# A change to a kernel

A Trainium2 kernel in raw Bass for eight cores. Each change is traced through the code before it is run; then its result is given, and at the end why.

## The inputs

From the reference program:

~~~python
kernel_name = 'mk_conv_preact_d4_conv_nchw1024_r4_341577'
~~~

The reference program's inputs, by name, type and shape, before any split over the cores:

~~~text
x: float32 [16, 256, 32, 32]
L0_conv_W: float32 [8, 32, 288]
L0_conv_b: float32 [8, 32]
L1_conv_weight: float32 [256, 256]
L1_conv_bias: float32 [256, 1]
L2_conv_w_qkv: float32 [768, 256]
L2_conv_w_lin: float32 [256, 256, 1, 1]
L2_conv_b_lin: float32 [256]
L3_conv_w_qkv: float32 [768, 256]
L3_conv_w_lin: float32 [256, 256, 1, 1]
L3_conv_b_lin: float32 [256]
~~~

## The kernel

This version passes the check below.

~~~python
from collections import namedtuple
from contextlib import ExitStack
import concourse.bass as bass
import numpy as np
from concourse import mybir
F32 = mybir.dt.float32
ALU = mybir.AluOpType
ACT = mybir.ActivationFunctionType
AX = mybir.AxisListType
CORES = 8
P = 128
ALL_B, C, HH, WW = 16, 256, 32, 32
B = ALL_B // CORES
N = HH * WW
CH = C // P
GN_EPS = 1e-5
CG = 32
GH = P // CG
K = 3
TAPS = K * K
PADW = WW + K - 1
ROWS = 16
PART = ROWS + K - 1
PIECES = CH * 2
HEADS, D = 16, 16
I = D // 2
TOK4 = N // C
SCALE = D ** -0.5
BANK = 512
U = C // P
Q, KEY = 0, 1
SQ = 32
TB = P // SQ
S = SQ // TB
TL = 2
TH = SQ // TL
A, Bs = 0, 1
EVENTS = [("conv0", 0), ("conv1", 0), ("conv0", 1), ("conv1", 1), (A, 0), (A, 1)]
EV = {e: i for i, e in enumerate(EVENTS)}
Tile = namedtuple("Tile", "layer batch j t")
TILES = [Tile(layer, b, j, (layer * B + b) * TOK4 + j) for layer in (A, Bs) for b in range(B) for j in range(TOK4)]
LAST = len(TILES) - 1
LAYER = B * TOK4
E_HALVES = ((D // 2, D), (0, D // 2))
ZEROS = 6
def tile(t):
    return TILES[t] if 0 <= t <= LAST else None
def quadrant(g, q):
    return g ^ (q // 2 | q % 2 << 1)
def ends(t):
    return t and t.layer == A and t.j == TOK4 - 1
def late_input(t):
    return t and t.layer == Bs and t.j == 0
def build(nc, xr, x, w0, w1, b1, wq, wl, bl, rope, y):
    ctx = ExitStack()
    with ctx:
        def sb(name, shape):
            return ctx.enter_context(nc.sbuf_tensor(name, shape, F32))
        def sem(name):
            return ctx.enter_context(nc.semaphore(name))
        X = sb("X", [P, B, CH, N])
        rope_sb = sb("rope_sb", [P, 2, TOK4, U, 2, D])
        b1_sb = sb("b1_sb", [P, CH])
        bl_sb = sb("bl_sb", [P, 2, CH])
        w0_sb = sb("w0_sb", [P, PIECES, TAPS + 1, CG])
        ones = sb("ones", [P, BANK])
        w1_sb = sb("w1_sb", [P, CH, C])
        wq_sb = sb("wq_sb", [P, 2, CH, 3 * C])
        wl_sb = sb("wl_sb", [P, 2, CH, C])
        ne = len(EVENTS)
        bn6 = sb("bn6", [P, ne, CH, TOK4, 6])
        stats = sb("stats", [P, ne, 2, SQ])
        folded = sb("folded", [P, ne, 3, SQ])
        group_mv = sb("group_mv", [P, ne, 2, TB])
        group_ve = sb("group_ve", [P, ne, TB])
        group_neg = sb("group_neg", [P, ne, TB])
        mhalf = sb("mhalf", [P, TB])
        group_norm = sb("group_norm", [P, ne, 2, TB])
        norm = sb("norm", [P, ne, 2, SQ])
        XR = [sb(f"XR{b}", [P, PIECES, PART, PADW]) for b in range(B)]
        x_bn6 = sb("x_bn6", [P, B, PIECES, 6])
        x_stats = sb("x_stats", [P, B, 2, 2, SQ])
        x_folded = sb("x_folded", [P, B, 2, 3, SQ])
        x_group_mv = sb("x_group_mv", [P, B, 2, TB])
        x_group_ve = sb("x_group_ve", [P, B, TB])
        x_group_neg = sb("x_group_neg", [P, B, TB])
        x_group_norm = sb("x_group_norm", [P, B, 2, TB])
        x_norm = sb("x_norm", [P, B, 2, 2, SQ])
        TS = sb("TS", [P, CH, N])
        XN = [sb(f"XN{b}", [P, CH, N]) for b in range(B)]
        RA, RB = ([[sb(f"{n}{w}{i}", [P, U, C]) for i in range(2)] for w in (Q, KEY)] for n in ("RA", "RB"))
        E = [sb(f"E{i}", [P, U, C]) for i in range(2)]
        peak = sb("peak", [P, 2, 2, U, HEADS])
        total, rtotal = (sb(n, [P, 2, U, HEADS]) for n in ("total", "rtotal"))
        o_rtotal = sb("o_rtotal", [P, 2, U * HEADS])
        KZ = [sb(f"KZ{i}", [P, D, U + 1, HEADS]) for i in range(2)]
        QZ = [sb(f"QZ{i}", [P, HEADS, U + 1, D]) for i in range(2)]
        KT = [sb(f"KT{i}", [P, TH, U * D, TL]) for i in range(2)]
        QT = [sb(f"QT{i}", [P, TH, U * HEADS, TL]) for i in range(2)]
        VT = [sb(f"VT{i}", [P, TH, D, TL]) for i in range(2)]
        o_sums = [sb(f"o_sums{i}", [P, D + 1, U * HEADS]) for i in range(2)]
        o_sb = [sb(f"o_sb{i}", [P, D, U, HEADS]) for i in range(2)]
        lin_sb = [sb(f"lin_sb{i}", [P, CH, C]) for i in range(2)]
        last_x = sb("last_x", [P, CH, C])
        V4 = sb("V4", [P, TB, TH, D, TL])
        C4 = sb("C4", [P, TB, TH, D + 1, TL])
        pairs = [ctx.enter_context(nc.psum_tensor(f"pair{i}", [P, U * BANK], F32)) for i in range(4)]
        banks = [pair[:, c * BANK:(c + 1) * BANK] for pair in pairs for c in range(2)]
        CV = [pairs[b * CH:(b + 1) * CH] for b in range(B)]
        L1 = [[(0, banks[0]), (BANK, banks[1]), (N, banks[2]), (N + BANK, banks[3][:, 0:C]), (N + BANK + C, banks[5][:, 0:C])],
              [(n * BANK, banks[4 + n]) for n in range(4)]]
        L1_ALL = [len(L1[0]), len(L1[0]) + len(L1[1])]
        QB, CT, SPARE, W = banks[2:6]
        OT = pairs[3]
        W_HALVES = (W, banks[0])
        q_bank = [SPARE if late_input(t) else QB for t in TILES]
        KV = pairs[0][:].rearrange("p (u w n) -> p u w n", u=U, w=2)
        xr_loaded = [[sem(f"xr_loaded{b}{q}") for q in range(PIECES)] for b in range(B)]
        x_loaded = [[sem(f"x_loaded{b}{m}") for m in range(CH)] for b in range(B)]
        w0_loaded, w1_loaded = sem("w0_loaded"), sem("w1_loaded")
        attn_loaded = [sem(f"attn_loaded{layer}") for layer in (A, Bs)]
        ones_done, half_done, counts_done, zeros_done = sem("ones_done"), sem("half_done"), sem("counts_done"), sem("zeros_done")
        x_bn_done, x_aggr_done, x_fold_done, x_mv_done = sem("x_bn_done"), sem("x_aggr_done"), sem("x_fold_done"), sem("x_mv_done")
        x_ve_done, x_neg_done, x_rstd_done, x_shift_done = sem("x_ve_done"), sem("x_neg_done"), sem("x_rstd_done"), sem("x_shift_done")
        x_norm_ready, x_normed_act, x_normed_dve = sem("x_norm_ready"), sem("x_normed_act"), sem("x_normed_dve")
        taps_done = sem("taps_done")
        ts_done = [sem(f"ts_done{m}") for m in range(CH)]
        res_done, res_pool = sem("res_done"), sem("res_pool")
        bn_done = [sem(f"bn_done{e}") for e in range(ne)]
        aggr_done, fold_done, mv_done = sem("aggr_done"), sem("fold_done"), sem("mv_done")
        ve_done, neg_done, rstd_done, shift_done, norm_ready = sem("ve_done"), sem("neg_done"), sem("rstd_done"), sem("shift_done"), sem("norm_ready")
        xn1_done, l1_done, l1_sum = sem("xn1_done"), sem("l1_done"), sem("l1_sum")
        xn_done, kv_done, q_done = sem("xn_done"), sem("kv_done"), sem("q_done")
        rot_done = (sem("rotq_done"), sem("rotk_done"))
        vt_done, v4_done = sem("vt_done"), sem("v4_done")
        add_done = (sem("addq_done"), sem("addk_done"))
        peak_done = (sem("peakq_done"), sem("peakk_done"))
        sub_done = (sem("subq_done"), sem("subk_done"))
        exp_done = (sem("expq_done"), sem("expk_done"))
        sum_done, rsum_done, div_done = sem("sum_done"), sem("rsum_done"), sem("div_done")
        o_turned, o_rsum = sem("o_turned"), sem("o_rsum")
        kt_done, qt_done = sem("kt_done"), sem("qt_done")
        ctx_half, ctx_sum, ctx_done, o_sum, o_done = sem("ctx_half"), sem("ctx_sum"), sem("ctx_done"), sem("o_sum"), sem("o_done")
        lin_done, w_done, out_done, last_out = sem("lin_done"), sem("w_done"), sem("out_done"), sem("last_out")
        last_x_done = sem("last_x_done")
        stored = [sem(f"stored{i}") for i in range(2)]
        block = ctx.enter_context(nc.Block())
        def quads(a):
            return a.rearrange("p (e g j) -> p e g j", g=TB, j=TOK4)
        def natural(a):
            return a.rearrange("p (e j g) -> p e g j", g=TB, j=TOK4)
        @block.sync
        def _(sp):
            def load_x(b, m):
                sp.dma_start(X[:, b, m, :], x[b, m * P:(m + 1) * P, :]).then_inc(x_loaded[b][m], 16)
            def after_tap(b, tap):
                sp.wait_ge(taps_done, b * (TAPS + 1) + tap + 1)
            def load_pieces(b):
                for q in range(PIECES):
                    sp.dma_start(XR[b][:, q].rearrange("p r c -> p (r c)"), xr[b, :, q, :]).then_inc(xr_loaded[b][q], 16)
            load_pieces(0)
            sp.dma_start(w0_sb[:], w0).then_inc(w0_loaded, 16)
            load_pieces(1)
            sp.wait_ge(x_norm_ready, 1)
            load_x(0, 0)
            after_tap(0, 1)
            load_x(0, 1)
            after_tap(0, 4)
            sp.dma_start(w1_sb[:], w1).then_inc(w1_loaded, 16)
            sp.dma_start(b1_sb[:], b1).then_inc(w1_loaded, 16)
            after_tap(0, 6)
            load_x(1, 0)
            after_tap(0, 9)
            load_x(1, 1)
            for m in range(CH):
                after_tap(1, 2 + 2 * m)
                sp.dma_start(wq_sb[:, A, m], wq[:, A, m]).then_inc(attn_loaded[A], 16)
            after_tap(1, 6)
            sp.dma_start(rope_sb[:], rope).then_inc(attn_loaded[A], 16)
            after_tap(1, 8)
            sp.dma_start(wl_sb[:, A], wl[:, A]).then_inc(attn_loaded[A], 16)
            sp.dma_start(bl_sb[:], bl).then_inc(attn_loaded[A], 16)
            sp.wait_ge(kv_done, 1)
            sp.dma_start(wq_sb[:, Bs], wq[:, Bs]).then_inc(attn_loaded[Bs], 16)
            sp.dma_start(wl_sb[:, Bs], wl[:, Bs]).then_inc(attn_loaded[Bs], 16)
            for t in TILES[:LAST]:
                if t.layer == Bs:
                    sp.wait_ge(out_done, t.t + 1)
                    sp.dma_start(y[t.batch, :, t.j * C:(t.j + 1) * C].rearrange("(m p) n -> p m n", p=P),
                                 lin_sb[t.t % 2][:]).then_inc(stored[t.t % 2], 16)
            t = TILES[LAST]
            for n, (a, b) in enumerate(E_HALVES):
                sp.wait_ge(last_out, n + 1)
                sp.dma_start(y[t.batch, :, t.j * C + a * HEADS:t.j * C + b * HEADS].rearrange("(m p) n -> p m n", p=P),
                             lin_sb[LAST % 2][:, :, a * HEADS:b * HEADS]).then_inc(stored[LAST % 2], 16)
            for i in range(2):
                sp.wait_ge(stored[i], 16 * (B * TOK4 // 2 + (len(E_HALVES) - 1) * (i == LAST % 2)))
        @block.tensor
        def _(pe):
            def grouped(b):
                pe.wait_ge(x_normed_act, (b + 1) * 2)
                pe.wait_ge(x_normed_dve, (b + 1) * 2)
                pe.wait_ge(w0_loaded, 16)
                for tap in range(TAPS + 1):
                    kh, kw = divmod(tap, K)
                    for q in range(PIECES):
                        m, c = divmod(q, 2)
                        for g in range(GH):
                            r = quadrant(g, q)
                            rows = slice(r * CG, (r + 1) * CG)
                            image = XR[b][rows, q, kh:kh + ROWS, kw:kw + WW] if tap < TAPS else ones[rows, :]
                            last = pe.matmul(CV[b][m][g * CG:(g + 1) * CG, c * BANK:(c + 1) * BANK], w0_sb[rows, q, tap, :],
                                             image, start=tap == 0, stop=tap == TAPS, tile_position=(r * CG, g * CG))
                    last.then_inc(taps_done, 1)
            def pointwise(b):
                for m in range(CH):
                    pe.wait_ge(ts_done[m], b + 1)
                for at, out in L1[b]:
                    mo, n = divmod(at, N)
                    if at == N + BANK + C:
                        pe.wait_ge(ts_done[0], B)
                        pe.wait_ge(ts_done[1], B)
                    for k in range(CH):
                        pe.wait_ge(xn1_done, b * CH + k + 1)
                        last = pe.matmul(out, w1_sb[:, k, mo * P:(mo + 1) * P],
                                         XN[b][:, k, n:n + out.shape[1]], start=k == 0, stop=k == CH - 1)
                    last.then_inc(l1_done, 1)
            def keep_clock(n, bank=SPARE):
                for _ in range(n):
                    pe.matmul(bank, ones[:, 0:P], ones[:], start=True, stop=True)
            pe.wait_ge(ones_done, 1)
            pe.wait_ge(xr_loaded[0][2], 16)
            keep_clock(6)
            for b in range(B):
                grouped(b)
            pe.wait_ge(w1_loaded, 32)
            pointwise(0)
            keep_clock(6)
            def q(t):
                if late_input(t):
                    pe.wait_ge(rot_done[KEY], t.t - 1)
                    keep_clock(2)
                pe.wait_ge(xn_done, t.t + 1)
                if t.t and not late_input(t):
                    pe.wait_ge(rot_done[Q], t.t)
                for u in range(U):
                    for k in range(CH):
                        tokens = XN[t.batch][:, k, t.j * C + u * P:t.j * C + (u + 1) * P].rearrange("p (r g) -> p g r", g=TB)
                        for g in range(TB):
                            last = pe.matmul(q_bank[t.t][g * SQ:(g + 1) * SQ, u * C:(u + 1) * C], tokens[:, g],
                                             wq_sb[:, t.layer, k, 0:C], start=k == 0, stop=k == CH - 1,
                                             tile_position=(0, g * SQ))
                last.then_inc(q_done, 1)
            def kv(t):
                pe.wait_ge(xn_done, t.t + 1)
                if t.t:
                    pe.wait_ge(rot_done[KEY], t.t)
                    pe.wait_ge(vt_done, t.t)
                for u in range(U):
                    for k in range(CH):
                        last = pe.matmul(pairs[0][:, u * BANK:(u + 1) * BANK],
                                         XN[t.batch][:, k, t.j * C + u * P:t.j * C + (u + 1) * P],
                                         wq_sb[:, t.layer, k, C:3 * C], start=k == 0, stop=k == CH - 1)
                last.then_inc(kv_done, 1)
            def context(t):
                if t.t:
                    pe.wait_ge(ctx_done, t.t)
                pe.wait_ge(v4_done, t.t + 1)
                pe.wait_ge(kt_done, t.t + 1)
                for s in range(S):
                    for cg in range(TB):
                        tok = s * TB + cg
                        out = CT[cg * SQ:(cg + 1) * SQ, s * TB * D:(s + 1) * TB * D].rearrange("p (b e) -> p b e", b=TB)
                        last = pe.matmul(out, KT[t.t % 2][:, tok // TL, :, tok % TL], V4[:, :, tok // TL, :, tok % TL],
                                         start=True, stop=True, tile_position=(0, cg * SQ))
                last.then_inc(ctx_sum, 1)
            def attend(t):
                if t.t:
                    pe.wait_ge(o_turned, t.t)
                else:
                    pe.wait_ge(l1_sum, L1_ALL[1])
                pe.wait_ge(qt_done, t.t + 1)
                pe.wait_ge(ctx_done, t.t + 1)
                if t.t == LAST:
                    pe.wait_ge(ctx_half, 1)
                for s in range(S):
                    for tb in range(TB):
                        tok = tb * S + s
                        at = s // (S // 2) * BANK + s % (S // 2) * TB * (D + 1)
                        out = OT[tb * SQ:(tb + 1) * SQ, at:at + TB * (D + 1)].rearrange("p (b e) -> p b e", b=TB)
                        last = pe.matmul(out, QT[t.t % 2][:, tok // TL, :, tok % TL], C4[:, :, tok // TL, :, tok % TL],
                                         start=True, stop=True, tile_position=(0, tb * SQ))
                last.then_inc(o_sum, 1)
            def linear(t):
                if t.t:
                    pe.wait_ge(w_done, t.t)
                pe.wait_ge(o_done, t.t + 1)
                for m in range(CH):
                    for u in range(U):
                        last = pe.matmul(W[:, m * C:(m + 1) * C], wl_sb[:, t.layer, u, m * P:(m + 1) * P],
                                         o_sb[t.t % 2][:, :, u, :], start=u == 0, stop=u == U - 1)
                last.then_inc(lin_done, 1)
            pe.wait_ge(attn_loaded[A], 16 * 5)
            first, second, third = TILES[0:3]
            kv(first)
            q(first)
            pointwise(1)
            kv(second)
            context(first)
            q(second)
            kv(third)
            attend(first)
            q(third)
            pe.wait_ge(attn_loaded[Bs], 16 * 2)
            for t in TILES[1:]:
                n2, p = tile(t.t + 2), tile(t.t - 1)
                context(t)
                linear(p)
                if t.t == LAST - 1:
                    keep_clock(2)
                if n2:
                    q(n2)
                attend(t)
                if t.t == LAST - 1:
                    keep_clock(3)
                elif t.t == LAST:
                    keep_clock(2)
                if n2:
                    kv(n2)
            def last_linear():
                t = TILES[LAST]
                pe.wait_ge(w_done, LAST)
                for n, (a, b) in enumerate(E_HALVES):
                    pe.wait_ge(o_done, LAST + 1 + n)
                    for m in range(CH):
                        for u in range(U):
                            last = pe.matmul(W_HALVES[n][:, m * P:(m + 1) * P], wl_sb[:, t.layer, u, m * P:(m + 1) * P],
                                             o_sb[LAST % 2][:, a:b, u, :], start=u == 0, stop=u == U - 1)
                    last.then_inc(lin_done, 1)
            last_linear()
        @block.scalar
        def _(act):
            def normalize_pieces(b):
                act.wait_ge(x_norm_ready, b + 1)
                for q in range(2):
                    m, c = divmod(q, 2)
                    inside = XR[b][:, q, 1 - c:1 - c + ROWS + 1, 1:1 + WW]
                    act.activation(inside, inside, ACT.Identity, bias=x_norm[:, b, c, 1, m:m + 1],
                                   scale=x_norm[:, b, c, 0, m:m + 1]).then_inc(x_normed_act, 1)
            def normalize(e, b, dst, src, m):
                return act.activation(dst, src, ACT.Identity, bias=norm[:, e, 1, m:m + 1], scale=norm[:, e, 0, m:m + 1])
            def pointwise_input(b):
                act.wait_ge(norm_ready, EV["conv0", b] + 1)
                for m in range(CH):
                    normalize(EV["conv0", b], b, XN[b][:, m, :], X[:, b, m, :], m).then_inc(xn1_done, 1)
            act.wait_ge(zeros_done, ZEROS)
            act.wait_ge(ones_done, 1)
            for g in range(TB):
                rows = slice(g * SQ, (g + 1) * SQ)
                act.activation(C4[rows, g, :, D, :], ones[rows, 0:SQ].rearrange("p (a b) -> p a b", b=TL), ACT.Copy)
            for b in range(B):
                normalize_pieces(b)
            pointwise_input(0)
            def attention_input(t):
                if t.layer == A:
                    act.wait_ge(l1_done, L1_ALL[t.batch])
                    e = EV["conv1", t.batch]
                else:
                    act.wait_ge(kv_done, t.t - LAYER + 1)
                    act.wait_ge(q_done, t.t - LAYER + 1)
                    e = EV[A, t.batch]
                act.wait_ge(norm_ready, e + 1)
                for m in range(CH):
                    last = normalize(e, t.batch, XN[t.batch][:, m, t.j * C:(t.j + 1) * C].rearrange("p (c g) -> p c g", g=TB),
                                     X[:, t.batch, m, :].rearrange("p (c j g) -> p j c g", j=TOK4, g=TB)[:, t.j], m)
                last.then_inc(xn_done, 1)
            def exp(t, w):
                act.wait_ge(sub_done[w], t.t + 1)
                if w == Q:
                    if t.t >= 2:
                        act.wait_ge(qt_done, t.t - 1)
                    out = QZ[t.t % 2][:, :, 0:U + 1:2, :].rearrange("p m u n -> p u m n")
                    act.activation(out, RA[w][t.t % 2][:].rearrange("p u (m n) -> p u m n", n=D), ACT.Exp).then_inc(exp_done[w], 1)
                else:
                    act.activation(E[t.t % 2][:], RA[w][t.t % 2][:], ACT.Exp).then_inc(exp_done[w], 1)
            def spread_v(t, squares):
                if squares[0] == 0:
                    if t.t:
                        act.wait_ge(ctx_sum, t.t)
                    act.wait_ge(vt_done, t.t + 1)
                for tb in squares:
                    rows = slice(tb * SQ, (tb + 1) * SQ)
                    last = act.activation(V4[rows, tb], VT[t.t % 2][rows], ACT.Copy)
                if squares[-1] == TB - 1:
                    last.then_inc(v4_done, 1)
            def spread_context(t):
                if t.t:
                    act.wait_ge(o_sum, t.t)
                act.wait_ge(ctx_sum, t.t + 1)
                for cg in range(TB if t.t < LAST else TB // 2):
                    rows = slice(cg * SQ, (cg + 1) * SQ)
                    last = act.activation(C4[rows, cg, :, 0:D].rearrange("p a e b -> p a b e"),
                                          CT[rows, :].rearrange("p (s b e) -> p b s e", s=S, b=TB),
                                          ACT.Copy, scale=SCALE)
                last.then_inc(ctx_done, 1)
            def leave_linear(t):
                if t.t >= 2:
                    act.wait_ge(out_done, t.t - 1)
                if t.t >= B * TOK4 + 2:
                    act.wait_ge(stored[t.t % 2], 16 * ((t.t - B * TOK4) // 2))
                act.wait_ge(lin_done, t.t + 1)
                for m in range(CH):
                    last = act.activation(lin_sb[t.t % 2][:, m, :], W[:, m * C:(m + 1) * C], ACT.Identity,
                                          bias=bl_sb[:, t.layer, m:m + 1])
                last.then_inc(w_done, 1)
            def soften(t):
                spread_v(t, (0, 1))
                exp(t, KEY)
                spread_v(t, (2, 3))
                exp(t, Q)
            for t in TILES[0:2]:
                attention_input(t)
            pointwise_input(1)
            for t in TILES[2:TOK4]:
                attention_input(t)
            act.wait_ge(zeros_done, ZEROS)
            act.wait_ge(attn_loaded[A], 16 * 5)
            soften(TILES[0])
            for t in TILES:
                n1, n2, n3, p = tile(t.t + 1), tile(t.t + 2), tile(t.t + 3), tile(t.t - 1)
                spread_context(t)
                if late_input(n2):
                    attention_input(n2)
                if n1:
                    soften(n1)
                if p:
                    leave_linear(p)
                if n3 and t.t and not late_input(n3):
                    attention_input(n3)
        @block.vector
        def _(dve):
            def gn_fold(e):
                counts = (TOK4, TOK4) if EVENTS[e][0] == A else (2, 3) if EVENTS[e] == ("conv1", 0) else (2, 2)
                dve.wait_ge(bn_done[e], sum(counts))
                for m in range(CH):
                    last = dve.bn_aggr(stats[:, e, :, m], bn6[:, e, m, 0:counts[m], :])
                last.then_inc(aggr_done, 1)
                dve.wait_ge(aggr_done, e + 1)
                dve.transpose(folded[:, e, 1:3], stats[:, e]).then_inc(fold_done, 1)
                dve.wait_ge(fold_done, e + 1)
                for g in range(TB):
                    last = dve.bn_aggr(group_mv[:, e, :, g], folded[:, e, :, g * 8:(g + 1) * 8].rearrange("p s c -> p c s"))
                last.then_inc(mv_done, 1)
                dve.wait_ge(mv_done, e + 1)
                dve.tensor_scalar(group_ve[:, e], group_mv[:, e, 1], GN_EPS, None, ALU.add).then_inc(ve_done, 1)
                dve.tensor_scalar(group_neg[:, e], group_mv[:, e, 0], -1.0, None, ALU.mult).then_inc(neg_done, 1)
            def gn_end(e):
                dve.wait_ge(shift_done, e + 1)
                dve.transpose(norm[:, e], group_norm[:, e].unsqueeze(3).to_broadcast([P, 2, TB, 8])).then_inc(norm_ready, 1)
            def gn(e):
                gn_fold(e)
                gn_end(e)
            def half_stats(e, b, m, c):
                dve.bn_stats(bn6[:, e, m, c, :], X[:, b, m, c * BANK:(c + 1) * BANK]).then_inc(bn_done[e], 1)
            low, high = slice(0, P // 2), slice(P // 2, P)
            swapped = ((low, high), (high, low))
            def x_fold(b):
                for q in range(PIECES):
                    m, c = divmod(q, 2)
                    dve.wait_ge(xr_loaded[b][q], 16)
                    dve.bn_stats(x_bn6[:, b, q, :], XR[b][:, q, 1:1 + ROWS, 1:1 + WW]).then_inc(x_bn_done, 1)
                    dve.wait_ge(x_bn_done, PIECES * b + q + 1)
                    dve.bn_aggr(x_stats[:, b, c, :, m], x_bn6[:, b, q:q + 1, :]).then_inc(x_aggr_done, 1)
                dve.wait_ge(x_aggr_done, PIECES * (b + 1))
                dve.transpose(x_folded[:, b, 0, 1:3], x_stats[:, b, 0])
                for here, there in swapped:
                    last = dve.transpose(x_folded[here, b, 1, 1:3], x_stats[there, b, 1])
                last.then_inc(x_fold_done, 1)
                dve.wait_ge(x_fold_done, b + 1)
                for g in range(TB):
                    last = dve.bn_aggr(x_group_mv[:, b, :, g],
                                       x_folded[:, b, :, :, g * 8:(g + 1) * 8].rearrange("p k s c -> p k c s"))
                last.then_inc(x_mv_done, 1)
                dve.wait_ge(x_mv_done, b + 1)
                dve.tensor_scalar(x_group_ve[:, b], x_group_mv[:, b, 1], GN_EPS, None, ALU.add).then_inc(x_ve_done, 1)
                dve.tensor_scalar(x_group_neg[:, b], x_group_mv[:, b, 0], -1.0, None, ALU.mult).then_inc(x_neg_done, 1)
            def x_gn_end(b):
                dve.wait_ge(x_shift_done, b + 1)
                dve.transpose(x_norm[:, b, 0], x_group_norm[:, b].unsqueeze(3).to_broadcast([P, 2, TB, 8]))
                for here, there in swapped:
                    last = dve.transpose(x_norm[there, b, 1], x_group_norm[here, b].unsqueeze(3).to_broadcast([P // 2, 2, TB, 8]))
                last.then_inc(x_norm_ready, 1)
            def normalize_pieces(b):
                dve.wait_ge(x_norm_ready, b + 1)
                for q in range(2, PIECES):
                    m, c = divmod(q, 2)
                    inside = XR[b][:, q, 1 - c:1 - c + ROWS + 1, 1:1 + WW]
                    dve.tensor_scalar(inside, inside, x_norm[:, b, c, 0, m:m + 1], x_norm[:, b, c, 1, m:m + 1],
                                      ALU.mult, ALU.add).then_inc(x_normed_dve, 1)
            def trade(b, m):
                if b:
                    dve.wait_ge(res_done, m + 1)
                dve.wait_ge(taps_done, (b + 1) * (TAPS + 1))
                dve.transpose(TS[:, m, :].rearrange("p (w o) -> p w o", w=WW),
                              CV[b][m][:].rearrange("p (h w) -> p w h", h=HH)).then_inc(ts_done[m], 1)
            def add_traded(b, m):
                dve.wait_ge(ts_done[m], b + 1)
                dve.wait_ge(x_loaded[b][m], 16)
                dve.tensor_tensor(X[:, b, m, :], X[:, b, m, :], TS[:, m, :], ALU.add).then_inc(res_done, 1)
            def conv0_stats(b, m):
                if b and m == 0:
                    dve.wait_ge(res_pool, 1)
                else:
                    dve.wait_ge(res_done, b + m + 1)
                for c in range(2):
                    half_stats(EV["conv0", b], b, m, c)
            def pointwise_sum(b, q):
                at, out = L1[b][q]
                m, n = divmod(at, N)
                now = X[:, b, m, n:n + out.shape[1]]
                dve.wait_ge(l1_done, b * L1_ALL[0] + q + 1)
                dve.scalar_tensor_tensor(out=now, in0=out, scalar=b1_sb[:, m:m + 1], in1=now,
                                         op0=ALU.add, op1=ALU.add).then_inc(l1_sum, 1)
            def pointwise_stats(b, q):
                at, out = L1[b][q]
                m, n = divmod(at, N)
                dve.wait_ge(l1_sum, b * L1_ALL[0] + q + 1)
                dve.bn_stats(bn6[:, EV["conv1", b], m, q - 2 * m, :], X[:, b, m, n:n + out.shape[1]]).then_inc(bn_done[EV["conv1", b]], 1)
            dve.wait_ge(counts_done, 3)
            for b in range(B):
                x_fold(b)
                x_gn_end(b)
                normalize_pieces(b)
            for m in range(CH):
                trade(0, m)
            for m in range(CH):
                add_traded(0, m)
            for m in range(CH):
                conv0_stats(0, m)
            gn(EV["conv0", 0])
            for m in range(CH):
                trade(1, m)
            def rotate(t, w):
                src = q_bank[t.t].rearrange("p (u n) -> p u n", u=U) if w == Q else KV[:, :, 0, :]
                ra, rb = RA[w][t.t % 2][:], RB[w][t.t % 2][:]
                cos, sin = (rope_sb[:, w, t.j, :, k, :] for k in range(2))
                if w == Q:
                    src, ra, rb = (a.rearrange("p u (h d) -> p u h d", d=D) for a in (src, ra, rb))
                    cos, sin = (a.unsqueeze(2).to_broadcast([P, U, HEADS, D]) for a in (cos, sin))
                    halves = [(slice(None), slice(None), slice(None), slice(x * I, (x + 1) * I)) for x in range(2)]
                else:
                    src, ra, rb = (a.rearrange("p u (d h) -> p u d h", d=D) for a in (src, ra, rb))
                    cos, sin = (a.unsqueeze(3).to_broadcast([P, U, D, HEADS]) for a in (cos, sin))
                    halves = [(slice(None), slice(None), slice(x * I, (x + 1) * I), slice(None)) for x in range(2)]
                x0, x1 = halves
                dve.wait_ge(q_done if w == Q else kv_done, t.t + 1)
                dve.tensor_tensor(ra, src, cos, ALU.mult)
                dve.tensor_tensor(rb[x0], src[x1], sin[x0], ALU.mult)
                dve.tensor_tensor(rb[x1], src[x0], sin[x1], ALU.mult).then_inc(rot_done[w], 1)
            def softmax_axis(a, w):
                return a[:].rearrange("p u (m n) -> p u m n", n=D)
            def peaks(t, w):
                dve.wait_ge(add_done[w], t.t + 1)
                dve.tensor_reduce(peak[:, t.t % 2, w], softmax_axis(RA[w][t.t % 2], w), AX.X, ALU.max).then_inc(peak_done[w], 1)
            def sums(t):
                dve.wait_ge(exp_done[KEY], t.t + 1)
                dve.tensor_reduce(total[:, t.t % 2], softmax_axis(E[t.t % 2], KEY), AX.X, ALU.add).then_inc(sum_done, 1)
                dve.wait_ge(sum_done, t.t + 1)
                dve.reciprocal(rtotal[:, t.t % 2], total[:, t.t % 2]).then_inc(rsum_done, 1)
            def transpose_v(t):
                if t.t >= 2:
                    dve.wait_ge(v4_done, t.t - 1)
                dve.transpose(VT[t.t % 2][:].rearrange("p a e b -> p e a b"),
                              KV[:, :, 1, :].rearrange("p u (e h) -> p e u h", e=D)).then_inc(vt_done, 1)
            def transpose_k(t):
                if t.t >= 2:
                    dve.wait_ge(ctx_sum, t.t - 1)
                dve.wait_ge(div_done, t.t + 1)
                for u in range(U):
                    last = dve.transpose(KT[t.t % 2][:, :, u * D:(u + 1) * D, :].rearrange("p a d b -> p d a b"),
                                         KZ[t.t % 2][:, :, u:u + 2, :])
                last.then_inc(kt_done, 1)
            def transpose_q(t):
                if t.t >= 2:
                    dve.wait_ge(o_sum, t.t - 1)
                dve.wait_ge(exp_done[Q], t.t + 1)
                for u in range(U):
                    last = dve.transpose(QT[t.t % 2][:, :, u * HEADS:(u + 1) * HEADS, :].rearrange("p a h b -> p h a b"),
                                         QZ[t.t % 2][:, :, u:u + 2, :])
                last.then_inc(qt_done, 1)
            def spread_last():
                t = TILES[LAST]
                dve.wait_ge(o_sum, LAST)
                dve.wait_ge(ctx_sum, LAST + 1)
                for cg in range(TB // 2, TB):
                    rows = slice(cg * SQ, (cg + 1) * SQ)
                    last = dve.tensor_scalar(C4[rows, cg, :, 0:D].rearrange("p a e b -> p a b e"),
                                             CT[rows, :].rearrange("p (s b e) -> p b s e", s=S, b=TB), SCALE, None, ALU.mult)
                last.then_inc(ctx_half, 1)
            def transpose_o(t):
                if t.t >= 2:
                    dve.wait_ge(o_done, t.t - 1)
                dve.wait_ge(o_sum, t.t + 1)
                out = o_sums[t.t % 2]
                half = TB * S // 2 * (D + 1)
                heads = OT[:].rearrange("p (k n) -> p k n", k=2)[:, :, 0:half].rearrange("p k (t e) -> p e k t", e=D + 1)
                dve.transpose(out[:].rearrange("p e (k t) -> p e k t", k=2), heads).then_inc(o_turned, 1)
                dve.wait_ge(o_turned, t.t + 1)
                dve.reciprocal(o_rtotal[:, t.t % 2], out[:, D]).then_inc(o_rsum, 1)
            def statistics(t):
                dve.wait_ge(out_done, t.t + 1)
                for m in range(CH):
                    dve.bn_stats(bn6[:, EV[A, t.batch], m, t.j, :], X[:, t.batch, m, t.j * C:(t.j + 1) * C]).then_inc(bn_done[EV[A, t.batch]], 1)
            dve.wait_ge(w1_loaded, 32)
            dve.wait_ge(attn_loaded[A], 16 * 5)
            for q in range(L1_ALL[0]):
                pointwise_sum(0, q)
                pointwise_stats(0, q)
            gn_fold(EV["conv1", 0])
            conv0_stats(1, 0)
            gn_end(EV["conv1", 0])
            add_traded(1, 1)
            conv0_stats(1, 1)
            gn_fold(EV["conv0", 1])
            gn_end(EV["conv0", 1])
            first, second = TILES[0:2]
            rotate(first, KEY)
            rotate(first, Q)
            transpose_v(first)
            peaks(first, KEY)
            peaks(first, Q)
            pointwise_sum(1, 0)
            pointwise_stats(1, 0)
            pointwise_sum(1, 1)
            sums(first)
            pointwise_stats(1, 1)
            pointwise_sum(1, 2)
            pointwise_sum(1, 3)
            transpose_k(first)
            transpose_q(first)
            rotate(second, KEY)
            pointwise_stats(1, 2)
            transpose_v(second)
            peaks(second, KEY)
            rotate(second, Q)
            pointwise_stats(1, 3)
            sums(second)
            peaks(second, Q)
            transpose_k(second)
            transpose_o(first)
            for t in TILES[1:]:
                n1, n2, pp = tile(t.t + 1), tile(t.t + 2), tile(t.t - 2)
                if n1:
                    rotate(n1, KEY)
                    if late_input(n2):
                        gn_end(EV[A, n2.batch])
                    rotate(n1, Q)
                    transpose_v(n1)
                    peaks(n1, KEY)
                transpose_q(t)
                if t.t == LAST:
                    spread_last()
                if n1:
                    peaks(n1, Q)
                    sums(n1)
                if t.t == 1:
                    gn_fold(EV["conv1", 1])
                    transpose_o(t)
                    transpose_k(n1)
                    gn_end(EV["conv1", 1])
                    continue
                if t.t < LAST:
                    transpose_o(t)
                if pp and pp.layer == A:
                    statistics(pp)
                if n1:
                    transpose_k(n1)
                if ends(pp):
                    gn_fold(EV[A, pp.batch])
            i = LAST % 2
            dve.wait_ge(o_sum, LAST + 1)
            dve.wait_ge(lin_done, LAST - 1)
            turned = ((D // 2, D + 1), (0, D // 2))
            half = TB * S // 2 * (D + 1)
            heads = OT[:].rearrange("p (k n) -> p k n", k=2)[:, :, 0:half].rearrange("p k (t e) -> p e k t", e=D + 1)
            for n, (a, b) in enumerate(E_HALVES):
                first, end = turned[n]
                dve.transpose(o_sums[i][:, first:end].rearrange("p e (k t) -> p e k t", k=2), heads[:, first:end]).then_inc(o_turned, 1)
                dve.wait_ge(o_turned, LAST + 1 + n)
                if n == 0:
                    dve.reciprocal(o_rtotal[:, i], o_sums[i][:, D]).then_inc(o_rsum, 1)
                    dve.wait_ge(o_rsum, LAST + 1)
                dve.tensor_tensor(o_sb[i][:, a:b].rearrange("p e u h -> p e (u h)"), o_sums[i][:, a:b],
                                  o_rtotal[:, i].unsqueeze(1).to_broadcast([P, b - a, U * HEADS]), ALU.mult).then_inc(o_done, 1)
            dve.wait_ge(stored[i], 16 * (B * TOK4 // 2 - 1))
            dve.wait_ge(last_x_done, 1)
            for n, (a, b) in enumerate(E_HALVES):
                dve.wait_ge(lin_done, LAST + 1 + n)
                out = slice(a * HEADS, b * HEADS)
                dve.tensor_tensor(lin_sb[i][:, :, out], W_HALVES[n][:, 0:CH * P].rearrange("p (m n) -> p m n", m=CH), last_x[:, :, out],
                                  ALU.add).then_inc(last_out, 1)
        @block.gpsimd
        def _(pool):
            pool.memset(ones[:], 1.0).then_inc(ones_done, 1)
            pool.memset(mhalf[:], -0.5).then_inc(half_done, 1)
            pool.memset(stats[:], 0.0).then_inc(counts_done, 1)
            pool.memset(x_stats[:], 0.0).then_inc(counts_done, 1)
            pool.memset(folded[:, :, 0], 1.0)
            pool.memset(x_folded[:, :, :, 0], 1.0).then_inc(counts_done, 1)
            for zeros in (*(z[:, :, 1, :] for z in KZ + QZ), V4[:], C4[:]):
                pool.memset(zeros, 0.0).then_inc(zeros_done, 1)
            def x_gn(b):
                pool.wait_ge(x_ve_done, b + 1)
                pool.tensor_tensor(x_group_norm[:, b, 0], x_group_ve[:, b], mhalf[:], ALU.pow).then_inc(x_rstd_done, 1)
                pool.wait_ge(x_rstd_done, b + 1)
                pool.wait_ge(x_neg_done, b + 1)
                pool.tensor_tensor(x_group_norm[:, b, 1], x_group_neg[:, b], x_group_norm[:, b, 0], ALU.mult).then_inc(x_shift_done, 1)
            def gn(e):
                pool.wait_ge(ve_done, e + 1)
                pool.tensor_tensor(group_norm[:, e, 0], group_ve[:, e], mhalf[:], ALU.pow).then_inc(rstd_done, 1)
                pool.wait_ge(rstd_done, e + 1)
                pool.wait_ge(neg_done, e + 1)
                pool.tensor_tensor(group_norm[:, e, 1], group_neg[:, e], group_norm[:, e, 0], ALU.mult).then_inc(shift_done, 1)
            def add_traded(b, m):
                pool.wait_ge(ts_done[m], b + 1)
                pool.wait_ge(x_loaded[b][m], 16)
                pool.tensor_tensor(X[:, b, m, :], X[:, b, m, :], TS[:, m, :], ALU.add).then_inc(res_pool, 1)
            pool.wait_ge(half_done, 1)
            for b in range(B):
                x_gn(b)
            gn(EV["conv0", 0])
            add_traded(1, 0)
            pool.wait_ge(zeros_done, ZEROS)
            for e in (EV["conv1", 0], EV["conv0", 1]):
                gn(e)
            shape = [P, U, HEADS, D]
            def rows(a):
                return a.rearrange("p u (m n) -> p u m n", n=D)
            def spread(a):
                return a.unsqueeze(3).to_broadcast(shape)
            def add(t, w):
                pool.wait_ge(rot_done[w], t.t + 1)
                ra = RA[w][t.t % 2][:]
                pool.tensor_tensor(ra, ra, RB[w][t.t % 2][:], ALU.add).then_inc(add_done[w], 1)
            def sub(t, w):
                pool.wait_ge(peak_done[w], t.t + 1)
                ra = rows(RA[w][t.t % 2][:])
                pool.tensor_tensor(ra, ra, spread(peak[:, t.t % 2, w]), ALU.subtract).then_inc(sub_done[w], 1)
            def divide_k(t):
                pool.wait_ge(rsum_done, t.t + 1)
                if t.t >= 2:
                    pool.wait_ge(kt_done, t.t - 1)
                i = t.t % 2
                pool.tensor_tensor(KZ[i][:, :, 0:U + 1:2, :].rearrange("p m u n -> p u m n"), rows(E[i][:]),
                                   spread(rtotal[:, i]), ALU.mult).then_inc(div_done, 1)
            def divide_o(t):
                if t.t >= 2:
                    pool.wait_ge(lin_done, t.t - 1)
                pool.wait_ge(o_rsum, t.t + 1)
                i = t.t % 2
                pool.tensor_tensor(o_sb[i][:].rearrange("p e u h -> p e (u h)"), o_sums[i][:, 0:D],
                                   o_rtotal[:, i].unsqueeze(1).to_broadcast([P, D, U * HEADS]), ALU.mult).then_inc(o_done, 1)
            def residual(t):
                pool.wait_ge(w_done, t.t + 1)
                if t.layer == A:
                    now = X[:, t.batch, :, t.j * C:(t.j + 1) * C]
                    last = pool.tensor_tensor(now, lin_sb[t.t % 2][:], now, ALU.add)
                else:
                    for m in range(CH):
                        out = quads(lin_sb[t.t % 2][:, m])
                        last = pool.tensor_tensor(out, out, natural(X[:, t.batch, m, t.j * C:(t.j + 1) * C]), ALU.add)
                last.then_inc(out_done, 1)
            def each(stage, t):
                for w in (KEY, Q):
                    stage(t, w)
            first = TILES[0]
            each(add, first)
            each(sub, first)
            divide_k(first)
            for t in TILES:
                n1, pp = tile(t.t + 1), tile(t.t - 2)
                if pp:
                    residual(pp)
                if t.t == 0:
                    add(n1, KEY)
                    sub(n1, KEY)
                    add(n1, Q)
                    divide_k(n1)
                    sub(n1, Q)
                    divide_o(t)
                elif n1:
                    each(add, n1)
                    each(sub, n1)
                    divide_k(n1)
                    if t.t == 1:
                        gn(EV["conv1", 1])
                    divide_o(t)
                    if ends(pp):
                        gn(EV[A, pp.batch])
            t = TILES[LAST]
            for m in range(CH):
                last = pool.tensor_scalar(quads(last_x[:, m]), natural(X[:, t.batch, m, t.j * C:(t.j + 1) * C]),
                                          bl_sb[:, t.layer, m:m + 1], None, ALU.add)
            last.then_inc(last_x_done, 1)
            residual(TILES[LAST - 1])
def kernel(x, L0_conv_W, L0_conv_b, L1_conv_weight, L1_conv_bias, L2_conv_w_qkv, L2_conv_w_lin, L2_conv_b_lin,
           L3_conv_w_qkv, L3_conv_w_lin, L3_conv_b_lin):
    import concourse.bacc as bacc
    from concourse.bass_utils import run_bass_kernel_spmd
    def halves(v):
        v = np.asarray(v)
        v = v.reshape(CH, P, -1).transpose(1, 0, 2)
        return np.ascontiguousarray(v[:, :, 0] if v.shape[2] == 1 else v)
    def quads(v, axis):
        return np.take(v, np.arange(v.shape[axis]).reshape(-1, TB, TOK4).transpose(0, 2, 1).reshape(-1), axis=axis)
    def qkv(w):
        q, k, v = np.asarray(w).reshape(HEADS, 3, D, C).transpose(1, 0, 2, 3)
        return halves(np.concatenate([a.reshape(C, C) for a in (q, k.transpose(1, 0, 2), v.transpose(1, 0, 2))]).T)
    def layers(of, *vs):
        return np.ascontiguousarray(np.stack([of(v) for v in vs], axis=1))
    tokens = np.arange(N, dtype=np.float32).reshape(U, P, TOK4).transpose(1, 2, 0)
    tokens = np.stack([tokens.reshape(SQ, TB, TOK4, U).transpose(1, 0, 2, 3).reshape(P, TOK4, U), tokens], axis=1)
    freq = (np.float32(1) / np.float32(10000) ** (np.arange(0, D, 2, dtype=np.float32) / np.float32(D))).astype(np.float32)
    angle = tokens[..., None] * freq
    cos, sin = np.cos(angle), np.sin(angle)
    rope = np.stack([np.concatenate([cos, cos], axis=-1), np.concatenate([-sin, sin], axis=-1)], axis=-2).astype(np.float32)
    def turned(parts):
        return np.stack([np.concatenate([parts[q][quadrant(r, q)] for r in range(GH)]) for q in range(PIECES)], axis=1)
    w0 = np.asarray(L0_conv_W).reshape(CH, GH, CG, CG, TAPS).transpose(0, 1, 3, 4, 2)
    bias = np.zeros((CH, GH, CG, 1, CG), np.float32)
    bias[:, :, 0, 0, :] = np.asarray(L0_conv_b).reshape(CH, GH, CG)
    w0 = quads(np.concatenate([w0, bias], axis=3), 4)
    w0 = turned([w0[q // 2] for q in range(PIECES)])
    def pieces(image):
        image = np.pad(image, ((0, 0), (1, 1), (1, 1))).reshape(CH, GH, CG, PADW, PADW)
        rows = [image[q // 2, :, :, q % 2 * ROWS:q % 2 * ROWS + PART] for q in range(PIECES)]
        return turned(rows).reshape(P, PIECES, PART * PADW)
    shared = {
        "w0": np.ascontiguousarray(w0),
        "w1": halves(np.asarray(L1_conv_weight).T), "b1": halves(np.asarray(L1_conv_bias).reshape(C)),
        "wq": layers(qkv, quads(np.asarray(L2_conv_w_qkv).reshape(HEADS, 3 * D, C), 0), L3_conv_w_qkv),
        "wl": layers(lambda w: halves(np.asarray(w).reshape(C, C).T), L2_conv_w_lin, L3_conv_w_lin),
        "bl": layers(halves, L2_conv_b_lin, L3_conv_b_lin),
        "rope": np.ascontiguousarray(rope),
    }
    images = np.asarray(x).reshape(CORES, B, C, HH, WW)
    maps = [{"xr": np.stack([pieces(image) for image in images[core]]),
             "x": np.ascontiguousarray(quads(images[core].reshape(B, C, N), 2)), **shared} for core in range(CORES)]
    nc = bacc.Bacc("TRN2", target_bir_lowering=False, num_devices=1)
    args = [nc.dram_tensor(n, a.shape, mybir.dt.from_np(a.dtype), kind="ExternalInput").ap() for n, a in maps[0].items()]
    y = nc.dram_tensor("y", (B, C, N), F32, kind="ExternalOutput").ap()
    build(nc, *args, y)
    r = run_bass_kernel_spmd(nc, maps, core_ids=list(range(CORES)))
    return np.concatenate([r.results[core]["y"] for core in range(CORES)]).reshape(ALL_B, C, HH, WW)
~~~

## The check

Each version is built for the chip and then run in the instruction-level simulator with its race detector on. The run must end, and the outputs must be finite and agree with the reference within bounds. A version can fail by a data race, a semaphore race, a deadlock, NaN or inf, wrong values, a read of memory that it has not written, or a refusal by the build. The simulator fills memory that was never written with NaN and refuses most reads of bytes that still belong to an earlier tile. The race detector takes semaphore waits and drains, with what follows from them, as order. Queue order serves between TensorE's matmuls and transposes, except in the row-tile case below; on another engine it does not order a compute instruction's write after an earlier compute instruction's read, whatever the distance. It also counts as data races, when nothing orders them, two engines on one PSUM bank and 32-partition quadrant, reads included; two matmuls from different row tiles of one tiling mode into one bank and quadrant; and two Pool instructions in which different Q7 cores both read or both write the same 16 partitions, the cores being counted from each operand's start partition. A wait on an engine's compute instruction covers its earlier compute instructions. Most reads of SBUF or PSUM bytes last written under another tensor's name are refused, padding included.

## Change 1, to the kernel above

~~~diff
--- before.py
+++ after.py
@@ -41,6 +41,7 @@
 TILES = [Tile(layer, b, j, (layer * B + b) * TOK4 + j) for layer in (A, Bs) for b in range(B) for j in range(TOK4)]
 LAST = len(TILES) - 1
 LAYER = B * TOK4
+LAST_SQUARES = TB - 1
 E_HALVES = ((D // 2, D), (0, D // 2))
 ZEROS = 6
 def tile(t):
@@ -315,7 +316,8 @@
             for t in TILES[1:]:
                 n2, p = tile(t.t + 2), tile(t.t - 1)
                 context(t)
-                linear(p)
+                if t.t < LAST:
+                    linear(p)
                 if t.t == LAST - 1:
                     keep_clock(2)
                 if n2:
@@ -324,7 +326,7 @@
                 if t.t == LAST - 1:
                     keep_clock(3)
                 elif t.t == LAST:
-                    keep_clock(2)
+                    linear(p)
                 if n2:
                     kv(n2)
             def last_linear():
@@ -397,7 +399,7 @@
                 if t.t:
                     act.wait_ge(o_sum, t.t)
                 act.wait_ge(ctx_sum, t.t + 1)
-                for cg in range(TB if t.t < LAST else TB // 2):
+                for cg in range(TB if t.t < LAST else LAST_SQUARES):
                     rows = slice(cg * SQ, (cg + 1) * SQ)
                     last = act.activation(C4[rows, cg, :, 0:D].rearrange("p a e b -> p a b e"),
                                           CT[rows, :].rearrange("p (s b e) -> p b s e", s=S, b=TB),
@@ -592,7 +594,7 @@
                 t = TILES[LAST]
                 dve.wait_ge(o_sum, LAST)
                 dve.wait_ge(ctx_sum, LAST + 1)
-                for cg in range(TB // 2, TB):
+                for cg in range(LAST_SQUARES, TB):
                     rows = slice(cg * SQ, (cg + 1) * SQ)
                     last = dve.tensor_scalar(C4[rows, cg, :, 0:D].rearrange("p a e b -> p a b e"),
                                              CT[rows, :].rearrange("p (s b e) -> p b s e", s=S, b=TB), SCALE, None, ALU.mult)
@@ -669,12 +671,14 @@
                     transpose_k(n1)
                     gn_end(EV["conv1", 1])
                     continue
-                if t.t < LAST:
+                if t.t < LAST - 1:
                     transpose_o(t)
                 if pp and pp.layer == A:
                     statistics(pp)
                 if n1:
                     transpose_k(n1)
+                if t.t == LAST - 1:
+                    transpose_o(t)
                 if ends(pp):
                     gn_fold(EV[A, pp.batch])
             i = LAST % 2
~~~

### Trace

1. Hunks in order.
 - `LAST_SQUARES = TB - 1` is 3; TB = 4, LAST = 15 (16 tiles).
 - PE: `linear(14)` leaves its place between `context(15)` and `attend(15)`.
 - PE: at t = 15 it now follows `attend(15)`, replacing `keep_clock(2)` (bank 4). It touches W (bank 5), o_sb[0], w_done, o_done, lin_done.
 - ACT: `spread_context(15)` covers cg 0, 1, 2 (partitions 0-95 of CT and C4).
 - DVE: `spread_last` covers only cg 3 (partitions 96-127).
 - DVE: at t = 14, `transpose_o(14)` moves behind `transpose_k(15)`; o_turned, o_rsum and kt_done are involved.

2. Does the split of C4 still cover everything once? ACT writes C4 rows 0-95, DVE rows 96-127, each with block cg of its own. Both read CT (bank 3), ACT in quadrants 0-2 and DVE in quadrant 3; the Trainium skill's PSUM page allows different quadrants of a bank at one time. `attend(15)` waits `ctx_done` 16 and `ctx_half` 1, so both parts precede the read. The operands keep their shapes, [32, ...] per square, and no gap is left.

3. Can the DVE move close a cycle? `transpose_k(15)` waits `ctx_sum` 14 and `div_done` 16. On Pool, the t = 14 trip runs `divide_k(n1)` before `divide_o(14)`, and its `rsum_done` 16 comes from `sums(15)`, already earlier on DVE. That needs `exp_done[KEY]` 16 from ACT's `soften(15)`, which needs `ctx_sum` 15 (`context(14)`) and not `transpose_o(14)`. Then `transpose_o(14)` waits `o_sum` 15 and `o_done` 13, and `attend(15)` gets `o_turned` 15. No cycle.

4. Does the PE move close a cycle? `attend(15)` needs `ctx_done` 16, posted by `spread_context(15)` before ACT reaches `leave_linear(14)`. `linear(14)` then waits `w_done` 14 (from `leave_linear(13)`, in ACT's t = 14 trip) and `o_done` 15. `leave_linear(14)` waits `lin_done` 15. The DVE tail waits `lin_done` 14 only, which is `linear(13)`. Everything can finish.

5. Are the tail's buffers free? The tail writes o_sums[1] and o_sb[1]; `lin_done` 14 covers `linear(13)`, the last reader of o_sb[1], and that matmul followed `o_done` 14, covering `divide_o(13)`'s reads of o_sums[1]. The tail reads OT (banks 6, 7), while `linear(14)` writes bank 5. Those are apart.

6. Who increments `o_done`? Pool's `divide_o(0..14)` gives 1 to 15; the DVE tail adds two more, for 16 and 17. Is Pool's fifteenth increment ordered before the first of DVE's? Before the change, `linear(14)` ran `pe.wait_ge(o_done, t.t + 1)` at 15 ahead of `attend(15)`, so `dve.wait_ge(o_sum, LAST + 1)` carried that knowledge to DVE. The wait now comes after `attend(15)` on PE, so `o_sum` 16 no longer implies it.

7. Does another line replace that order? `attend(15)` waits `o_turned` 15, `qt_done` 16, `ctx_done` 16, `ctx_half` 1. `o_turned` is DVE's own. `qt_done` 16 goes back to `exp_done[Q]` and `sub_done[Q]` 16, posted by Pool before `divide_o(14)`. `kt_done` 16 goes back to `div_done` 16, also before it in Pool's program. The tail's other waits before its increment are `lin_done` 14, its own `o_turned` 16 and `o_rsum` 16. `last_x_done` follows `divide_o(14)` on Pool, but DVE waits on it after both `o_done` increments. `transpose_o(14)` waits only `o_done` 13. Nothing closes it.

8. Consequence: with Pool late in `divide_o(14)`, `o_done` stands at 14, `attend(15)` finishes, and DVE's first tail multiply raises it to 15. The wait in `linear(14)` is then met by the wrong increment and PE reads o_sb[0] while Pool is still writing it. Likewise `last_linear`'s wait for 16 may be met by 14 + 2. Timing usually puts `divide_o(14)` earlier, since context, spread and attend intervene, but no wait guarantees it.

9. Remaining: `last_linear` writes W after `w_done` 15, so bank 5 is free. Removing `keep_clock(2)` takes away no wait or increment.

10. Ranking: the deciding fault is `o_done`, incremented by Pool and DVE without order while PE waits for 15. The o_sb[0] data race follows from the same hole. The forecast is a report of a semaphore race, with a data race as the second possibility.

Verdict before the run: it fails with a semaphore race (chance of passing: 8 in 100).

### Result

The version failed with a semaphore race.

~~~text
SemaphoreRace: DVE (I-3289) increments semaphore 179:o_done from 15 to 16 and is not ordered after PE (I-2102)'s wait for it >= 15, which can be met by Pool (I-3605) (incremented it to 15) and also by this update: on hardware the wait may pass after either.
~~~

## Trying a fix

Steps 6 to 8 found this. I-3289 is DVE's first tail multiply, taking `o_done` from 15 to 16; I-2102 is the wait for 15 in `linear(14)`; I-3605 is Pool's `divide_o(14)`. DVE must wait for Pool's fifteenth count before its first own increment.

~~~diff
--- before.py
+++ after.py
@@ -695,4 +695,5 @@
                     dve.reciprocal(o_rtotal[:, i], o_sums[i][:, D]).then_inc(o_rsum, 1)
                     dve.wait_ge(o_rsum, LAST + 1)
+                    dve.wait_ge(o_done, LAST)
                 dve.tensor_tensor(o_sb[i][:, a:b].rearrange("p e u h -> p e (u h)"), o_sums[i][:, a:b],
                                   o_rtotal[:, i].unsqueeze(1).to_broadcast([P, b - a, U * HEADS]), ALU.mult).then_inc(o_done, 1)
~~~

Counts 16 and 17 now follow all fifteen Pool increments that PE's wait for 15 counts, so neither can stand in for one, and `last_linear` keeps its meaning. The wait closes no cycle: `divide_o(14)` needs `lin_done` 13 and `o_rsum` 15, both posted without the tail. The remaining risk is another order that the old place of `linear(14)` supplied; the tail's buffers show none. Chance of passing: 93 in 100.

The patched version passed the check.

The run confirms the order that the added `dve.wait_ge(o_done, LAST)` supplies, and the forecast that no second fault follows; the patched version was not run on a chip. The patch cures the fault and keeps every line of the change. It gives up one overlap: DVE's first tail multiply, into `o_sb[1]`, can no longer start while Pool is in `divide_o(14)`, which writes `o_sb[0]`. No other place needs mending.

## Why change 1 failed

An increment that a `>=` wait does not count is safe when ordered after the wait, or after the increments that it counted. The old place of `linear(14)` gave the first order; the patch gives the second.

A chip could give wrong results (not run): engines are synchronised only by semaphores, as the Trainium skill's architecture page says, so with Pool late PE could read `o_sb[0]` before `divide_o(14)` has finished.

The trace in hindsight. The verdict before the run was right. Steps 6 and 7 decided it and hold: step 6 named the lost order, and step 7 tested the waits on the way to DVE's increment. The result answers step 6's question with no: DVE's increment races with PE's wait for 15 only if it is ordered neither after that wait nor after the Pool increments that the wait counted. Step 4 is too narrow where it says that the DVE tail waits for `lin_done` 14 only: after its two `o_done` increments the tail also waits for 16 and 17. `last_linear` posts both, so the step's conclusion that everything can finish stands. The data race on `o_sb[0]` in step 8 was not reported; it rests on the same hole. In the patched version DVE's two increments can only make 16 and 17, so 15 means that `divide_o(14)` has finished.

To carry over. When a wait is moved behind the instruction whose completion other engines wait on, check every semaphore it reads for a second incrementing engine that was ordered only through the old position.
